# A change to a kernel

A Trainium2 kernel in raw Bass. Each change is traced through the code before it is run; then its result is given, and at the end why.

## The inputs

From the reference program:

~~~python
kernel_name = 'mk_lm_tower_d1_tok_ids768_r4_bd8a55'
~~~

The reference program's inputs, by name, type and shape:

~~~text
x: int32 [16, 128]
itok_BS_0_15: int32 [16, 128]
itok_BS_0_3: int32 [16, 128]
itok_BS_0_9999: int32 [16, 128]
itok_BS_0_2047: int32 [16, 128]
fside_BS_age_tau: float32 [16, 128]
fside_BS_delays_tau: float32 [16, 128]
L0_tok_word_table: float32 [8000, 192]
L0_tok_modalities_table: float32 [16, 192]
L0_tok_seg_table: float32 [4, 192]
L0_tok_npi_table: float32 [2500, 192]
L0_tok_posi_table: float32 [512, 192]
L0_tok_age_w: float32 [1, 191]
L0_tok_age_b: float32 [191]
L0_tok_age_w0: float32 [1, 1]
L0_tok_age_b0: float32 [1]
L0_tok_delay_w: float32 [1, 191]
L0_tok_delay_b: float32 [191]
L0_tok_delay_w0: float32 [1, 1]
L0_tok_delay_b0: float32 [1]
L0_tok_ln_gamma: float32 [192]
L0_tok_ln_beta: float32 [192]
L0_attn_qkv_w: float32 [576, 192]
L0_attn_qkv_b: float32 [576]
L0_attn_proj_w: float32 [192, 192]
L0_attn_proj_b: float32 [192]
L0_attn_q_norm_w: float32 [16]
L0_attn_k_norm_w: float32 [16]
L0_ffn_ln_w: float32 [192]
L0_ffn_w_router: float32 [192, 16]
L0_ffn_wi: float32 [16, 192, 768]
L0_ffn_wo: float32 [16, 768, 192]
~~~

## The kernel

This version passes the check below. Parts that the changes do not touch are left out, as marked.

~~~python
from contextlib import ExitStack
import concourse.bass as bass
from concourse import mybir
F32 = mybir.dt.float32
BF16 = mybir.dt.bfloat16
I32 = mybir.dt.int32
U32 = mybir.dt.uint32
ALU = mybir.AluOpType
ACT = mybir.ActivationFunctionType
AX = mybir.AxisListType.X
P = 128
NSEQ = 16
D = 192
HALF = D // 2
HEADS = 12
HD = D // HEADS
GROUPS = 3
CHUNKS = HEADS // GROUPS
HPAD = 32
NE = 16
CAP = 64
FF = 768
FC = FF // P
SLOTS = NSEQ * CAP
SPLIT = SLOTS // P
NLISTS = NE * SPLIT
WCOL = 2 * FF + FC * D
GW = GROUPS * HPAD
MODAL_V, SEG_V, WORD_V, NPI_V, POS_V = 16, 4, 8000, 2500, 512
T2V = D - 1
NPAIR = NSEQ // 2
NBLK = (NSEQ * P - NE) // P + NE
ROW = 2 * D + 1
BIG = float(1 << 20)
# ... lines 35 to 41 left out
SHARED = 5512
ARENA_FIRST = 10
def tower_kernel(nc, t, out):
    assert NBLK == 31
    ctx = ExitStack()
    with ctx:
        def sb(name, shape, dt=F32):
            return ctx.enter_context(nc.sbuf_tensor(name, shape, dt))
        sems = {}
        def sem(name):
            if name not in sems:
                sems[name] = ctx.enter_context(nc.semaphore("s_" + name))
            return sems[name]
        weights = sb("weights", [P, NE * WCOL])
        w_by_expert = weights[:, :].rearrange("p (e c) -> p e c", e=NE)
        shared = sb("shared", [P, SHARED])
# ... lines 58 to 67 left out
        share_b = carver(shared, 0, SHARED)
# ... lines 69 to 73 left out
        qk_pad = [arena(2 * HEADS * HPAD) for _ in range(2)]
# ... lines 75 to 77 left out
        qT = [arena(HEADS * P) for _ in range(2)]
        v_aug = [arena(HEADS * (HD + 1)) for _ in range(2)]
        h_all = arena(NSEQ * D)
        oT = [arena(2 * P) for _ in range(2)]
        nT = oT
        probsT = [share_a(HEADS * P) for _ in range(2)]
        row = [share_a(ROW) for _ in range(2)]
        h1 = [share_a(D) for _ in range(2)]
        x2 = [share_a(D) for _ in range(2)]
        o_sb = [share_a(D) for _ in range(2)]
        grow = [share_b(ROW) for _ in range(4)]
        gT = [share_b(2 * P) for _ in range(2)]
        hid = [share_b(FF) for _ in range(2)]
        hidT = [share_b(FC * P) for _ in range(2)]
        res = [share_b(D) for _ in range(2)]
        ident = sb("ident", [P, P])
        identb = sb("identb", [P, 3, P], BF16)
        guard16 = [sb(f"guard16{u}", [P, HEADS], BF16) for u in range(2)]
        guardT = [sb(f"guardT{u}", [HEADS, P], BF16) for u in range(2)]
# ... lines 97 to 113 stand in the diff
        small = [sb(f"small{u}", [P, 160]) for u in range(2)]
        ms_qk = sb("ms_qk", [P, 2, 2 * HEADS])
        rs_qk = sb("rs_qk", [P, 2, 2 * HEADS])
# ... lines 117 to 119 left out
        top_i = [sb(f"top_i{u}", [P, 8], U32) for u in range(2)]
        onehot16 = [sb(f"onehot16{u}", [P, NE], BF16) for u in range(2)]
        total = sb("total", [P, NE])
        tokens = sb("tokens", [P, NLISTS])
        tok_col = [sb(f"tok_col{u}", [P, 1]) for u in range(2)]
        list_edge = sb("list_edge", [P, SPLIT])
        plan = shared[:, 1024:1424]
        blk_idx = sb("blk_idx", [P, NBLK])
        blk_pen = sb("blk_pen", [P, NBLK])
        blk_col = sb("blk_col", [P, NBLK], I32)
        blk_list = sb("blk_list", [P, NBLK], I32)
        gidx = [sb(f"gidx{k}", [P, 1], I32) for k in range(4)]
        oidx = [sb(f"oidx{u}", [P, 1], I32) for u in range(2)]
        psum = [ctx.enter_context(nc.psum_tensor(f"psum{u}", [P, 4, 512], F32)) for u in range(2)]
        psum_s = [psum[u][:, 0:3, :] for u in range(2)]
        psum_m = [psum[u][:, 3, :] for u in range(2)]
        def cols(tile, start, n):
            return tile[:, start:start + n]
        STATS, MV, RSTD1, MV2, RSTD2, MV3, RSTD3, SSQ, RSTDN = 0, 8, 10, 12, 14, 16, 18, 20, 22
        NMR1, NMR2, NMR3, STATS3, RSUM, TOP, NEGTOP, EXPS, ZSUM, ONEH, SCR = 24, 25, 26, 28, 72, 84, 92, 93, 109, 110, 126
        TOPF, PRIO, BASE, KEEP, DEST, SPLITNO = 144, 145, 146, 147, 148, 149
        pair_dram = nc.dram_tensor("pair_rows", [MODAL_V * SEG_V, D], F32).ap()
        rows = nc.dram_tensor("token_rows", [NSEQ * P, ROW], F32).ap()
        lists = nc.dram_tensor("expert_lists", [P * NLISTS, 1], F32).ap()
        def freed(eng, semaphore, value):
            if not isinstance(value, int) or value > 0:
                eng.wait_ge(semaphore, value)
        def seqs(i):
            return [(u, 2 * i + u) for u in range(2)]
        def phase_b(eng, blocks):
# ... lines 150 to 157 left out
            blocks(NBLK // 2 - 1, 0, both, ())
            blocks(NBLK // 2, 2, (0,), ())
        def next_blocks(q):
# ... lines 161 to 166 stand in the diff
            with eng.Fori(1, NPAIR - 3) as i:
                back(i, True, True, True)
            back(NPAIR - 3, True, True, True)
# ... lines 170 to 209 stand in the diff
                sp.dma_start(w_by_expert[:, e, 2 * FF:WCOL].rearrange("p (k f) -> p k f", k=FC),
                             t["wo"][e].rearrange("(k p) f -> p k f", p=P)).then_inc(sem("weights"), 16)
            def load_expert_at(e):
                at = e * WCOL
                sp.dma_start(weights[0:HALF, bass.ds(at, 2 * FF)].rearrange("p (k f) -> p k f", k=2),
                             t["wi"][bass.ds(e, 1), :, :].rearrange("o (k p) f -> p (o k) f", p=HALF)).then_inc(sem("weights"), 16)
                sp.dma_start(weights[:, bass.ds(at + 2 * FF, FC * D)].rearrange("p (k f) -> p k f", k=FC),
                             t["wo"][bass.ds(e, 1), :, :].rearrange("o (k p) f -> p (o k) f", p=P)).then_inc(sem("weights"), 16)
            def store_and_load(i, experts):
                for u, n in seqs(i):
                    sp.wait_ge(sem("out0"), n + 1)
                    sp.dma_start(out[bass.ds(n * P, P), :], x2[u]).then_inc(sem("out_plain"), 16)
                    sp.dma_start(rows[bass.ds(n * P, P), :], row[u]).then_inc(sem("out_plain"), 16)
                for e in experts:
                    load_expert_at(e)
            sp.wait_ge(sem("xn"), 2)
            for e in range(EARLY):
# ... lines 227 to 239 stand in the diff
        def _(pool):
            turn = {name: pool.alloc_register("turn_" + name) for name in ("idx4", "rp", "dest", "gidx", "res")}
            for name, first in (("idx4", 9), ("rp", 1), ("dest", 1), ("gidx", 9), ("res", 5)):
# ... lines 243 to 261 left out
            nc.gpsimd.iota(token_iota[:, :], [[P, NSEQ]], base=0, channel_multiplier=1,
                           allow_small_or_imprecise_dtypes=True).then_inc(sem("ident"), 1)
            nc.gpsimd.iota(list_edge[:, :], [[P, SPLIT]], base=P, channel_multiplier=0,
# ... lines 265 to 272 stand in the diff
                freed(pool, sem("summed"), 2 * i)
# ... lines 274 to 279 stand in the diff
                    ).then_inc(sem(f"gathered{u}"), 16)
            def power(i, src, made, done):
                for u, n in seqs(i):
                    pool.wait_ge(sem(made), n + 1)
                    G.tensor_tensor(cols(small[u], src[1], 1), cols(small[u], src[0], 1), mhalf[:, :], ALU.pow).then_inc(sem(done), 1)
            def embed(i):
                power(i, (MV + 1, RSTD1), "var1", "rstd1")
            def scale_shift(i):
                for u, n in seqs(i):
# ... lines 289 to 300 stand in the diff
                arrived("rp", n + 1)
                G.tensor_scalar(x2[u], row[u][:, 0:D], row[u][:, 2 * D:2 * D + 1], None, ALU.mult).then_inc(sem("rp_n"), 1)
                pool.wait_ge(sem("rp_n"), n + 1)
                G.tensor_tensor(x2[u], x2[u], row[u][:, D:2 * D], ALU.add).then_inc(sem("out0"), 1)
            def enlist(i, u):
# ... lines 306 to 309 left out
                ).then_inc(sem("listed"), 16)
            def start():
                for i in range(2):
# ... lines 313 to 321 stand in the diff
                enlist(i, 1)
                unrouted(i, 1)
            def back(i, with_front, with_tok, with_route):
                if with_tok:
                    embed(i + 2)
                if with_route:
# ... lines 328 to 344 stand in the diff
            def gather_rows(q, k0, us):
                for u in us:
# ... lines 347 to 350 left out
                    ).then_inc(sem(f"rows{k0 + u}"), 16)
# ... lines 352 to 363 left out
        def _(act):
            S = nc.scalar
            def normalize(dst, src, u, rstd, nmr):
                return S.activation(dst, src, ACT.Identity, scale=cols(small[u], rstd, 1), bias=cols(small[u], nmr, 1))
            def sines(i):
                for u, n in seqs(i):
                    r = turns[u].rearrange("p (k d) -> p k d", k=2)
                    a = terms[u][:, 4 * D:6 * D].rearrange("p (k d) -> p k d", k=2)
                    act.wait_ge(sem("reduced"), n + 1)
                    S.activation(a[:, :, 0:T2V], r[:, :, 0:T2V], ACT.Sin).then_inc(sem("sin"), 1)
# ... lines 374 to 378 left out
            def attn_in(i):
                for u, n in seqs(i):
                    act.wait_ge(sem("nmr2"), n + 1)
                    freed(act, sem("p_xT"), 2 * i)
                    normalize(xn[u], h_all[:, bass.ds(n * D, D)], u, RSTD2, NMR2).then_inc(sem("xn"), 1)
            def turn_x(i, u):
                act.wait_ge(sem("p_xT"), 2 * i + u + 1)
                S.copy(xT[u][0:HALF, :], psum_s[u][0:HALF, 2, 0:2 * P]).then_inc(sem("xT"), 1)
            def squared(i):
                for u, n in seqs(i):
# ... lines 389 to 400 stand in the diff
                S.copy(kT16[u][0:GW, :], psum_s[u][0:GW, 2, :]).then_inc(sem("kT16"), 1)
                act.wait_ge(sem("p_qT0"), n + 1)
                S.activation(qT16[u][0:GW, :], psum_s[u][0:GW, 1, :], ACT.Copy, scale=qk_scale[0:GW, 0:1]).then_inc(sem("qT16"), 1)
            def turn_qk(i, u):
                S.copy(kT[u][0:GW, :], psum_s[u][0:GW, 2, :])
                for g in range(GROUPS):
                    r = slice(g * HPAD, (g + 1) * HPAD)
                    last = S.activation(qT[u][r, :].rearrange("p (c g t) -> p c g t", c=CHUNKS, g=GROUPS)[:, :, g, :],
                                        psum_s[u][r, 1, :].rearrange("p (c t) -> p c t", c=CHUNKS), ACT.Copy, scale=qk_scale[r, 0:1])
# ... lines 410 to 416 stand in the diff
                    S.copy(nT[u][0:HALF, :], psum_m[u][0:HALF, 2 * P:4 * P]).then_inc(sem("nT"), 1)
            def exp_logits(i):
                for u, n in seqs(i):
                    act.wait_ge(sem("negtop"), n + 1)
                    act.wait_ge(sem("topi"), n + 1)
                    S.activation(cols(small[u], EXPS, NE), psum_m[u][:, LG:LG + NE], ACT.Exp,
                                 bias=cols(small[u], NEGTOP, 1), accum_out=cols(small[u], ZSUM, 1)).then_inc(sem("zsum"), 1)
            def exp_scores(i, u):
                act.wait_ge(sem("p_sT"), 2 * i + u + 1)
                S.activation(probsT[u], psum_s[u].rearrange("p b c -> p (b c)"), ACT.Exp).then_inc(sem("probs"), 1)
            def start():
# ... lines 428 to 430 left out
                sines(1)
                turn_x(0, 0)
# ... lines 433 to 443 stand in the diff
            def back(i, with_front, with_tok, with_route):
                turn_guard(i, 1)
                exp_scores(i, 0)
                if with_route:
# ... lines 448 to 468 stand in the diff
                if with_front:
                    turn_qk(i + 1, 0)
# ... lines 471 to 473 left out
                for u, n in seqs(i):
                    act.wait_ge(sem("nmr3"), n + 1)
                    freed(act, sem("out_plain"), 64 * i)
                    normalize(x2[u], h1[u], u, RSTD3, NMR3).then_inc(sem("x2"), 1)
# ... lines 478 to 486 stand in the diff
                    act.wait_ge(sem("b_gT"), 2 * q + u + 1)
                    S.copy(gT[u][0:HALF, :].rearrange("p (k c) -> p k c", k=2),
                           psum[u][0:HALF, 0:2, FF // 2:512]).then_inc(sem("gT"), 1)
            def relu(q, u):
                act.wait_ge(sem("b_hid"), 2 * q + u + 1)
                S.activation(hid[u].rearrange("p (k f) -> p k f", k=2), psum[u][:, 0:2, 0:FF // 2], ACT.Relu).then_inc(sem("hid"), 1)
# ... lines 493 to 502 left out
        def _(dve):
            V = nc.vector
# ... lines 505 to 538 stand in the diff
                for u, n in seqs(i):
                    freed(dve, sem("summed"), 2 * i)
                    for k in range(2):
                        V.scalar_tensor_tensor(a[u][:, k, :], t2v_w[:, k, :], tau[:, k, bass.ds(n, 1)], t2v_b[:, k, :],
                                               ALU.mult, ALU.add).then_inc(sem("arg"), 1)
                r = [turns[u].rearrange("p (k d) -> p k d", k=2) for u in range(2)]
                for u, n in seqs(i):
                    dve.wait_ge(sem("arg"), 2 * n + 2)
                    freed(dve, sem("sin"), 2 * i)
                    V.tensor_scalar(r[u], a[u], 1.0 / TWO_PI, ROUND, ALU.mult, ALU.add).then_inc(sem("turn0"), 1)
                for u, n in seqs(i):
                    dve.wait_ge(sem("turn0"), n + 1)
                    V.tensor_scalar(r[u], r[u], ROUND, None, ALU.subtract).then_inc(sem("turn1"), 1)
                for u, n in seqs(i):
                    x = a[u][:, :, 0:T2V]
                    dve.wait_ge(sem("turn1"), n + 1)
                    V.scalar_tensor_tensor(x, r[u][:, :, 0:T2V], -TWO_PI_HI, x, ALU.mult, ALU.add).then_inc(sem("turn2"), 1)
                for u, n in seqs(i):
                    x, y = a[u][:, :, 0:T2V], r[u][:, :, 0:T2V]
                    dve.wait_ge(sem("turn2"), n + 1)
                    V.scalar_tensor_tensor(y, y, -TWO_PI_LO, x, ALU.mult, ALU.add).then_inc(sem("turn3"), 1)
                for u, n in seqs(i):
                    y = r[u][:, :, 0:T2V]
                    dve.wait_ge(sem("turn3"), n + 1)
                    V.tensor_scalar(y, y, PI_BELOW, -PI_BELOW, ALU.min, ALU.max).then_inc(sem("reduced"), 1)
# ... lines 564 to 588 left out
                    V.tensor_reduce(h_of(u, n), terms[u].rearrange("p (k d) -> p d k", k=6), AX, ALU.add).then_inc(sem("summed"), 1)
# ... lines 590 to 614 left out
            def guard(i, u):
# ... lines 616 to 618 left out
                                ALU.max).then_inc(sem("guard"), 1)
# ... lines 620 to 622 left out
                    dve.wait_ge(sem("p_pv"), n + 1)
# ... lines 624 to 629 left out
            def residual(i):
                for u, n in seqs(i):
                    dve.wait_ge(sem("p_y"), n + 1)
                    freed(dve, sem("base"), 2 * i)
                    V.tensor_tensor(h1[u], psum_m[u][:, 0:D], h_of(u, n), ALU.add).then_inc(sem("h1"), 1)
                variance(i, lambda u, n: h1[u], "h1", "var3", STATS3, MV3, NORM_EPS, "3")
            def experts_in(i):
                for u, n in seqs(i):
                    s = small[u]
                    dve.wait_ge(sem("ssq"), n + 1)
                    V.tensor_scalar(cols(s, SSQ, 1), cols(s, SSQ + 1, 1), 1.0 / D, RMS_EPS, ALU.mult, ALU.add).then_inc(sem("ssq_e"), 1)
# ... lines 641 to 647 stand in the diff
                    if isinstance(i, int):
                        dve.wait_ge(sem("p_logit"), n + 1)
                    else:
                        dve.wait_ge(sem("p_logit"), logit_turn)
                        dve.reg_add(logit_turn, logit_turn, 1)
                    V.max(cols(small[u], TOP, 8), psum_m[u][:, LG:LG + NE]).then_inc(sem("top"), 1)
                for u, n in seqs(i):
                    s = small[u]
                    dve.wait_ge(sem("top"), n + 1)
                    V.tensor_scalar(cols(s, NEGTOP, 1), cols(s, TOP, 1), -1.0, None, ALU.mult).then_inc(sem("negtop"), 1)
# ... lines 658 to 667 left out
            def place(i):
# ... lines 669 to 672 left out
                    freed(dve, sem("listed"), 32 * i)
# ... lines 674 to 677 left out
                    dve.wait_ge(sem("total"), n + 1)
# ... lines 679 to 681 left out
                                           ALU.min, ALU.add).then_inc(sem("total"), 1)
# ... lines 683 to 700 left out
                for u, n in seqs(i):
                    s = small[u]
                    dve.wait_ge(sem("dest3"), n + 1)
                    V.scalar_tensor_tensor(cols(s, DEST, 1), cols(s, TOPF, 1), float(SPLIT), cols(s, DEST, 1), ALU.mult, ALU.add).then_inc(sem("dest4"), 1)
                for u, n in seqs(i):
                    dve.wait_ge(sem("dest4"), n + 1)
                    dve.wait_ge(sem("tokcol"), n + 1)
                    V.tensor_scalar(slot_i[u][:, :], cols(small[u], DEST, 1), float(NLISTS), None, ALU.subtract).then_inc(sem("dest"), 1)
            def start():
                reduce_args(0)
                sum_terms(0)
                shift(0, MV, RSTD1, NMR1, "1")
                second_norm(0)
# ... lines 714 to 729 stand in the diff
                if with_tok:
                    shift(i + 2, MV, RSTD1, NMR1, "1")
                if with_route:
                    place(i - 1)
                if with_front:
                    head_norm(i + 1)
# ... lines 736 to 741 stand in the diff
                shift(i, MV3, RSTD3, NMR3, "3")
                if with_front:
# ... lines 744 to 747 left out
            def planned(ins):
                steps[0] += 1
# ... lines 750 to 789 stand in the diff
                    j = 2 * q + u
                    at = dve.value_load(blk_list[0:1, bass.ds(j, 1)], min_val=0, max_val=NLISTS - 1)
                    if not isinstance(q, int) or q >= 2:
                        dve.wait_ge(sem(f"rows{k0 + u}"), 8 * (q - k0 // 2))
                    V.tensor_copy(gidx[k0 + u][:, :], tokens[:, bass.ds(at, 1)]).then_inc(sem("gidx"), 1)
            def blocks(q, k0, us, ahead):
# ... lines 796 to 798 left out
                    V.tensor_copy(hidT[u], psum[u][:, 2:4, :].rearrange("p b c -> p (b c)")[:, 0:FC * P]).then_inc(sem("hidT"), 1)
                for u in us:
                    j = 2 * q + u
                    at = dve.value_load(blk_list[0:1, bass.ds(j, 1)], min_val=0, max_val=NLISTS - 1)
                    freed(dve, sem(f"scattered{u}"), 16 * q)
                    V.tensor_tensor(oidx[u][:, :], tokens[:, bass.ds(at, 1)], blk_pen[:, bass.ds(j, 1)], ALU.add).then_inc(sem("oidx"), 1)
                    dve.wait_ge(sem("b_y"), j + 1)
                    dve.wait_ge(sem("oidx"), j + 1)
                    g = grow[k0 + u]
                    V.scalar_tensor_tensor(res[u], psum[u][:, 3, Y0:Y0 + D], g[:, 2 * D:2 * D + 1], g[:, D:2 * D],
# ... lines 809 to 814 stand in the diff
            T = nc.tensor
            def halves(dst, src, done):
                T.transpose(dst(0), src[:, 0:HALF], ident[:, :])
                T.transpose(dst(1), src[:, HALF:D], ident[:, :]).then_inc(sem(done), 1)
# ... lines 819 to 824 left out
            def turn_x(i, u):
                pe.wait_ge(sem("xn"), 2 * i + u + 1)
                freed(pe, sem("probs"), 2 * i + u - 1)
                halves(lambda k: psum_s[u][0:HALF, 2, k * P:(k + 1) * P], xn[u], "p_xT")
# ... lines 829 to 831 left out
                over_d(psum_s[u][:, 1, 0:D], xT[u], wqkv, 2 * D, D, True).then_inc(sem("p_qkv"), 1)
            def turn_qk(i, u):
                n = 2 * i + u
                pe.wait_ge(sem("qk"), n + 1)
                for c in range(CHUNKS):
                    last = T.transpose(psum_s[u][0:GW, 2, c * P:(c + 1) * P], k_pad(u)[:, c * GW:(c + 1) * GW], ident[:, :])
                last.then_inc(sem("p_kT"), 1)
                pe.wait_ge(sem("v"), n + 1)
                for c in range(CHUNKS):
                    last = T.transpose(psum_s[u][0:GW, 1, c * P:(c + 1) * P], qk_pad[u][:, c * GW:(c + 1) * GW], ident[:, :])
                last.then_inc(sem("p_qT0"), 1)
            def guard_scores(i, u):
# ... lines 844 to 846 left out
                pe.wait_ge(sem("qT"), n + 1)
                for h in range(HEADS):
                    c, g = divmod(h, GROUPS)
                    rows_ = slice(g * HPAD, g * HPAD + HD)
                    last = T.matmul(psum_s[u][:, g, c * P:(c + 1) * P], qT16[u][rows_, c * P:(c + 1) * P],
                                    kT16[u][rows_, c * P:(c + 1) * P], start=True, stop=True)
# ... lines 853 to 861 stand in the diff
                    while at < end:
# ... lines 863 to 868 stand in the diff
                last.then_inc(sem("p_sT"), 1)
            def attend(i, u):
                pe.wait_ge(sem("probs"), 2 * i + u + 1)
                freed(pe, sem("total"), 2 * i + 1 if not isinstance(i, int) or i else 0)
# ... lines 873 to 875 left out
                last.then_inc(sem("p_pv"), 1)
# ... lines 877 to 887 left out
                over_d(psum_m[u][:, LG:LG + NE], nT[u], wrout, 0, NE, False).then_inc(sem("p_logit"), 1)
            def places(i, u):
# ... lines 890 to 893 left out
                T.matmul(psum_m[u][:, LG + 2 * NE:LG + 3 * NE], identb[:, 1, :], onehot16[u][:, :], start=True, stop=True).then_inc(sem("p_prio"), 1)
# ... lines 895 to 899 left out
            def route(i):
                for stage in (turn_n, logits, places):
                    for u in range(2):
# ... lines 903 to 929 stand in the diff
                    turn_qk(i + 1, 1)
                project(i, 0)
# ... lines 932 to 937 left out
            pe.wait_ge(sem("ones"), 6)
            pe.wait_ge(sem("const"), 16 * N_CONST)
            phase_a(start, pe, back, route)
            pe.wait_ge(sem("blk_col"), 1)
# ... lines 942 to 961 left out
                    freed(pe, sem("res"), 2 * q)
# ... lines 963 to 966 left out
                    pe.wait_ge(sem("hidT"), 2 * q + u + 1)
# ... lines 968 to 973 left out
            pe.wait_ge(sem("weights"), 32 * NE)
            phase_b(pe, blocks)
def kernel(**inputs):
    import numpy as np
    import concourse.bacc as bacc
    from concourse.bass_utils import run_bass_kernel_spmd
# ... lines 980 to 985 stand in the diff
        "word_table": a[tok + "word_table"],
        "npi_table": a[tok + "npi_table"],
# ... lines 988 to 1008 stand in the diff
         for k, v in arrays.items()}
    out = nc.dram_tensor("tower_out", [NSEQ * P, D], F32, kind="ExternalOutput").ap()
# ... lines 1011 to 1013 left out
~~~

## The check

Each version is built for the chip and then run in the instruction-level simulator with its race detector on. The run must end, and the outputs must be finite and agree with the reference within bounds. A version can fail by a data race, a semaphore race, a deadlock, NaN or inf, wrong values, a read of memory that it has not written, or a refusal by the build. The simulator fills memory that was never written with NaN and refuses most reads of bytes that still belong to an earlier tile. The race detector takes semaphore waits and drains, with what follows from them, as order. Queue order serves between TensorE's matmuls and transposes, except in the row-tile case below; on another engine it does not order a compute instruction's write after an earlier compute instruction's read, whatever the distance. It also counts as data races, when nothing orders them, two engines on one PSUM bank and 32-partition quadrant, reads included; two matmuls from different row tiles of one tiling mode into one bank and quadrant; and two Pool instructions in which different Q7 cores both read or both write the same 16 partitions, the cores being counted from each operand's start partition. A wait on an engine's compute instruction covers its earlier compute instructions. Most reads of SBUF or PSUM bytes last written under another tensor's name are refused, padding included.

## Change 1, to the kernel above

~~~diff
--- before.py
+++ after.py
@@ -97,17 +97,16 @@
         wqkv = sb("wqkv", [HALF + 1, 2, 3 * D])
         wproj = sb("wproj", [HALF + 1, 2, D])
         wrout = sb("wrout", [HALF, 2, NE])
-        gamma_bc = sb("gamma_bc", [P, D])
-        beta_bc = sb("beta_bc", [P, D])
-        lnw_bc = sb("lnw_bc", [P, D])
-        t2v_w = sb("t2v_w", [P, 2, D])
-        t2v_b = sb("t2v_b", [P, 2, D])
+        vectors = sb("vectors", [P, 7, D])
+        t2v_w, t2v_b = vectors[:, 0:2, :], vectors[:, 2:4, :]
+        gamma_bc, beta_bc, lnw_bc = (vectors[:, k, :] for k in (4, 5, 6))
         tau = sb("tau", [P, 2, NSEQ])
         ids = sb("ids", [P, NSEQ, 4], I32)
         pair_table = shared[0:MODAL_V * SEG_V, 0:2 * D]
         rawid = shared[:, 2 * D:2 * D + 5 * NSEQ].bitcast(I32).rearrange("p (k n) -> p k n", k=5)
         wrapped = shared[:, 2 * D + 5 * NSEQ:2 * D + 10 * NSEQ].rearrange("p (k n) -> p k n", k=5)
-        qk_scale = sb("qk_scale", [P, 2])
+        qk_norm = sb("qk_norm", [GW, 2])
+        qk_scale = sb("qk_scale", [GW, 1])
         mhalf = sb("mhalf", [P, 1])
         expert_iota = sb("expert_iota", [P, NE])
         token_iota = sb("token_iota", [P, NSEQ])
@@ -161,6 +160,8 @@
             if isinstance(q, int) and q >= NBLK // 2 - 1:
                 return (0,) if q == NBLK // 2 - 1 else ()
             return (0, 1)
+        def further(i):
+            return not isinstance(i, int) or i + 3 < NPAIR
         def phase_a(start, eng, back, route):
             start()
             back(0, True, True, False)
@@ -170,40 +171,31 @@
             back(NPAIR - 2, True, False, True)
             back(NPAIR - 1, False, False, True)
             route(NPAIR - 1)
+        assert ARENA_FIRST - 4 == NPAIR - 2
         EARLY = 4
-        N_CONST = 19
+        N_CONST = 6
         LG = 0
         Y0 = 256
         block = ctx.enter_context(nc.Block())
         @block.sync
         def _(sp):
-            def const(dst, src):
-                sp.dma_start(dst, src).then_inc(sem("const"), 16)
-            const(pair_table[:, 0:D], t["modal_table"].unsqueeze(1).broadcast_to([MODAL_V, SEG_V, D]))
-            for m in range(MODAL_V):
-                sp.dma_start(pair_table[m * SEG_V:(m + 1) * SEG_V, D:2 * D], t["seg_table"]).then_inc(sem("seg"), 16)
-            const(rawid[:, :, :], t["ids"].rearrange("k p n -> p k n"))
-            const(tau[:, :, :], t["taus"].rearrange("k p n -> p k n"))
-            for k, a in enumerate(("age", "delay")):
-                for tile, x, x0 in ((t2v_w, "_w", "_w0"), (t2v_b, "_b", "_b0")):
-                    const(tile[:, k, 0:T2V], t[a + x].partition_broadcast(P))
-                    const(tile[:, k, T2V:D], t[a + x0].partition_broadcast(P))
-            const(gamma_bc[:, :], t["ln_gamma"].partition_broadcast(P))
-            const(beta_bc[:, :], t["ln_beta"].partition_broadcast(P))
-            const(lnw_bc[:, :], t["ln_w"].partition_broadcast(P))
-            sp.wait_ge(sem("memset"), 3)
-            const(wqkv[0:HALF, :, :], t["qkv_wT"].rearrange("(k p) f -> p k f", p=HALF))
-            const(wqkv[HALF:HALF + 1, 1, :], t["qkv_b"].unsqueeze(0))
-            const(wproj[0:HALF, :, :], t["proj_wT"].rearrange("(k p) f -> p k f", p=HALF))
-            const(wproj[HALF:HALF + 1, 1, :], t["proj_b"].unsqueeze(0))
-            const(wrout[:, :, :], t["w_router"].rearrange("(k p) f -> p k f", p=HALF))
-            for g in range(P // HPAD):
-                for j, name in enumerate(("q_norm_w", "k_norm_w")):
-                    sp.dma_start(qk_scale[g * HPAD:g * HPAD + HD, j:j + 1], t[name].unsqueeze(1)).then_inc(sem("qkw"), 16)
+            def load(name, dst, src):
+                sp.dma_start(dst, src).then_inc(sem(name), 16)
+            load("raw_ids", rawid[:, :, :], t["ids"].rearrange("k p n -> p k n"))
+            load("pair_parts", pair_table[:, 0:D], t["modal_table"].unsqueeze(1).broadcast_to([MODAL_V, SEG_V, D]))
+            load("pair_parts", pair_table[:, D:2 * D], t["seg_table"].unsqueeze(0).broadcast_to([MODAL_V, SEG_V, D]))
+            load("vectors", tau[:, :, :], t["taus"].rearrange("k p n -> p k n"))
+            load("vectors", vectors[:, :, :], t["vectors"].partition_broadcast(P))
+            sp.wait_ge(sem("pair_sum"), 1)
+            load("pair_stored", pair_dram, pair_table[:, 0:D])
+            load("const", wqkv[0:HALF, 0, :], t["qkv_wT"][0:HALF, :])
+            load("const", wqkv[0:HALF + 1, 1, :], t["qkv_wT"][HALF:D + 1, :])
+            load("const", wproj[0:HALF, 0, :], t["proj_wT"][0:HALF, :])
+            load("const", wproj[0:HALF + 1, 1, :], t["proj_wT"][HALF:D + 1, :])
+            load("const", wrout[:, :, :], t["w_router"].rearrange("(k p) f -> p k f", p=HALF))
+            load("const", qk_norm[:, :], t["qk_norm"])
             sp.wait_ge(sem("zeroed"), 1)
-            sp.dma_start(lists.rearrange("(p q) o -> p (q o)", p=P), tokens[:, :]).then_inc(sem("lists0"), 16)
-            sp.wait_ge(sem("pair_sum"), 1)
-            sp.dma_start(pair_dram, pair_table[:, 0:D]).then_inc(sem("pair_stored"), 16)
+            load("lists0", lists.rearrange("(p q) o -> p (q o)", p=P), tokens[:, :])
             def load_expert(e):
                 sp.dma_start(w_by_expert[0:HALF, e, 0:2 * FF].rearrange("p (k f) -> p k f", k=2),
                              t["wi"][e].rearrange("(k p) f -> p k f", p=HALF)).then_inc(sem("weights"), 16)
@@ -227,13 +219,19 @@
                 load_expert_at(e)
             with sp.Fori(0, ARENA_FIRST - EARLY) as i:
                 store_and_load(i, [i + EARLY])
-            for i in range(ARENA_FIRST - EARLY, NPAIR):
-                store_and_load(i, [])
+            sp.wait_ge(sem("summed"), NSEQ)
+            load_expert(ARENA_FIRST)
+            store_and_load(NPAIR - 2, [])
+            sp.wait_ge(sem("p_sT"), NSEQ)
+            for e in range(ARENA_FIRST + 1, NE - 2):
+                load_expert(e)
+            sp.wait_ge(sem("p_logit"), NSEQ)
+            load_expert(NE - 2)
+            load_expert(NE - 1)
+            store_and_load(NPAIR - 1, [])
             sp.wait_ge(sem("out_plain"), 32 * NSEQ)
             sp.wait_ge(sem("listed"), 16 * NSEQ)
             sp.dma_start(tokens[:, :], lists.rearrange("(p q) o -> p (q o)", p=P)).then_inc(sem("tokens"), 16)
-            for e in range(ARENA_FIRST, NE):
-                load_expert(e)
             sp.wait_ge(sem("scattered0"), 16 * ((NBLK + 1) // 2))
             sp.wait_ge(sem("scattered1"), 16 * (NBLK // 2))
         @block.gpsimd
@@ -265,8 +263,8 @@
                            allow_small_or_imprecise_dtypes=True).then_inc(sem("ident"), 1)
             nc.gpsimd.iota(blk_idx[:, :], [[1, NBLK]], base=0, channel_multiplier=0,
                            allow_small_or_imprecise_dtypes=True).then_inc(sem("ident"), 1)
-            pool.wait_ge(sem("pair_stored"), 16)
-            pool.wait_ge(sem("lists0"), 16)
+            for u in range(2):
+                nc.gpsimd.memset(qT[u][0:GW, :], 0.0).then_inc(sem("zeros"), 1)
             G = nc.gpsimd
             def gather_tables(i, u):
                 n = 2 * i + u
@@ -274,6 +272,8 @@
                 G.tensor_copy(idx4[u][:, :], ids[:, bass.ds(n, 1), :].rearrange("p a k -> p (a k)")).then_inc(sem("idx4"), 1)
                 arrived("idx4", n + 1)
                 for k, table in enumerate((t["word_table"], t["npi_table"], t["posi_table"], pair_dram)):
+                    if k == 3 and isinstance(i, int) and n == 0:
+                        pool.wait_ge(sem("pair_stored"), 16)
                     G.indirect_dma_start(
                         out=terms[u][:, k * D:(k + 1) * D], out_offset=None, in_=table,
                         in_offset=bass.IndirectOffsetOnAxis(ap=idx4[u][:, k:k + 1], axis=0),
@@ -289,12 +289,12 @@
                     h = h_all[:, bass.ds(n * D, D)]
                     pool.wait_ge(sem("ident"), 7)
                     pool.wait_ge(sem("ln1a"), n + 1)
-                    G.tensor_tensor(h, h, gamma_bc[:, :], ALU.mult).then_inc(sem("ln1b"), 1)
+                    G.tensor_tensor(h, h, gamma_bc, ALU.mult).then_inc(sem("ln1b"), 1)
                 for u, n in seqs(i):
                     h = h_all[:, bass.ds(n * D, D)]
                     pool.wait_ge(sem("ident"), 7)
                     pool.wait_ge(sem("ln1b"), n + 1)
-                    G.tensor_tensor(h, h, beta_bc[:, :], ALU.add).then_inc(sem("h"), 1)
+                    G.tensor_tensor(h, h, beta_bc, ALU.add).then_inc(sem("h"), 1)
                 power(i, (MV2 + 1, RSTD2), "var2", "rstd2")
             def unrouted(i, u):
                 n = 2 * i + u
@@ -313,9 +313,12 @@
                     for u in range(2):
                         gather_tables(i, u)
                     embed(i)
+                    if i == 0:
+                        pool.wait_ge(sem("vectors"), 32)
                     scale_shift(i)
                 for u in range(2):
                     gather_tables(2, u)
+                pool.wait_ge(sem("lists0"), 16)
             def route(i):
                 unrouted(i, 0)
                 enlist(i, 0)
@@ -328,17 +331,17 @@
                     route(i - 1)
                 if with_tok:
                     scale_shift(i + 2)
-                if not isinstance(i, int) or i + 3 < NPAIR:
+                if further(i):
                     gather_tables(i + 3, 0)
-                    gather_tables(i + 3, 1)
                 power(i, (MV3 + 1, RSTD3), "var3", "rstd3")
                 for u, n in seqs(i):
                     pool.wait_ge(sem("x2"), n + 1)
                     G.tensor_tensor(row[u][:, D:2 * D], x2[u], h1[u], ALU.add).then_inc(sem("base"), 1)
                 power(i, (SSQ, RSTDN), "ssq_e", "rstdn")
+                if further(i):
+                    gather_tables(i + 3, 1)
             pool.wait_ge(sem("g"), 3)
             pool.wait_ge(sem("ids"), 2)
-            pool.wait_ge(sem("const"), 16 * N_CONST)
             phase_a(start, pool, back, route)
             pool.wait_ge(sem("listed"), 16 * NSEQ)
             pool.wait_ge(sem("out_plain"), 32 * NSEQ)
@@ -389,12 +392,12 @@
                     act.wait_ge(sem("p_qkv"), n + 1)
                     freed(act, sem("ssqk0"), 2 * i)
                     S.activation(squares[u], psum_s[u][:, 0, 0:2 * D], ACT.Square).then_inc(sem("sq"), 1)
-            def values(i):
-                for u, n in seqs(i):
-                    act.wait_ge(sem("p_qkv"), n + 1)
-                    freed(act, sem("p_pv"), 2 * i)
-                    S.copy(v_aug[u].rearrange("p (h d) -> p h d", d=HD + 1)[:, :, 0:HD],
-                           psum_s[u][:, 1, 0:D].rearrange("p (h d) -> p h d", d=HD)).then_inc(sem("v"), 1)
+            def values(i, u):
+                n = 2 * i + u
+                act.wait_ge(sem("p_qkv"), n + 1)
+                freed(act, sem("p_pv"), n - 1 if not isinstance(i, int) or i else 0)
+                S.copy(v_aug[u].rearrange("p (h d) -> p h d", d=HD + 1)[:, :, 0:HD],
+                       psum_s[u][:, 1, 0:D].rearrange("p (h d) -> p h d", d=HD)).then_inc(sem("v"), 1)
             def turn_16(i, u):
                 n = 2 * i + u
                 act.wait_ge(sem("p_kT"), n + 1)
@@ -410,7 +413,7 @@
                 last.then_inc(sem("qT"), 1)
             def turn_guard(i, u):
                 act.wait_ge(sem("p_guardT"), 2 * i + u + 1)
-                S.activation(guardT[u][:, :], psum_s[u][0:HEADS, 0, 0:P], ACT.Copy, scale=-1.0).then_inc(sem("guardT"), 1)
+                S.activation(guardT[u][:, :], psum_m[u][0:HEADS, 2 * P:3 * P], ACT.Copy, scale=-1.0).then_inc(sem("guardT"), 1)
             def turn_n(i):
                 for u, n in seqs(i):
                     act.wait_ge(sem("p_nT"), n + 1)
@@ -433,11 +436,15 @@
                 turn_x(0, 1)
                 ln1(1)
                 squared(0)
-                values(0)
+                values(0, 0)
+                values(0, 1)
+                act.wait_ge(sem("qk_scale"), 1)
+                act.wait_ge(sem("zeros"), 4)
                 for u in range(2):
                     turn_16(0, u)
                     turn_qk(0, u)
                 turn_guard(0, 0)
+                sines(2)
             def route(i):
                 turn_n(i)
                 exp_logits(i)
@@ -448,21 +455,19 @@
                     turn_n(i - 1)
                 if with_front:
                     attn_in(i + 1)
-                if with_tok:
-                    sines(i + 2)
                 exp_scores(i, 1)
                 if with_front:
                     turn_x(i + 1, 0)
+                    turn_x(i + 1, 1)
                 if with_route:
                     exp_logits(i - 1)
-                if with_front:
-                    turn_x(i + 1, 1)
                 if with_tok:
                     ln1(i + 2)
                 if with_front:
                     squared(i + 1)
-                    values(i + 1)
+                    values(i + 1, 0)
                     turn_16(i + 1, 0)
+                    values(i + 1, 1)
                 for u, n in seqs(i):
                     act.wait_ge(sem("p_oT"), n + 1)
                     S.copy(oT[u][0:HALF, :], psum_m[u][0:HALF, 2 * P:4 * P]).then_inc(sem("oT"), 1)
@@ -478,9 +483,8 @@
                 for u, n in seqs(i):
                     act.wait_ge(sem("x2"), n + 1)
                     S.activation(o_sb[u], x2[u], ACT.Square, accum_out=cols(small[u], SSQ + 1, 1)).then_inc(sem("ssq"), 1)
-            act.wait_ge(sem("const"), 16 * N_CONST)
-            act.wait_ge(sem("qk_part"), 4)
-            act.wait_ge(sem("zeros"), 4)
+                if further(i):
+                    sines(i + 3)
             phase_a(start, act, back, route)
             def turn_rows(q, us, u):
                 if u in us:
@@ -505,34 +509,29 @@
             logit_turn = dve.alloc_register("turn_logit")
             dve.reg_mov(logit_turn, 1)
             for u in range(2):
-                V.memset(qk_pad[u], 0.0).then_inc(sem("zeros"), 1)
-                V.memset(qT[u][0:GW, :], 0.0).then_inc(sem("zeros"), 1)
                 for tile in (xT[u], oT[u]):
                     V.memset(tile[HALF:HALF + 1, :], 1.0).then_inc(sem("ones"), 1)
                 V.memset(v_aug[u].rearrange("p (h d) -> p h d", d=HD + 1)[:, :, HD:HD + 1], 1.0).then_inc(sem("ones"), 1)
             V.memset(tokens[:, :], 0.0).then_inc(sem("zeroed"), 1)
             V.memset(total[:, :], 0.0).then_inc(sem("total"), 1)
-            V.memset(qk_scale[:, :], 0.0).then_inc(sem("memset"), 1)
-            V.memset(wqkv[HALF:HALF + 1, 0, :], 0.0).then_inc(sem("memset"), 1)
-            V.memset(wproj[HALF:HALF + 1, 0, :], 0.0).then_inc(sem("memset"), 1)
-            dve.wait_ge(sem("const"), 16 * N_CONST)
-            dve.wait_ge(sem("seg"), 16 * MODAL_V)
-            pt = pair_table
-            V.tensor_tensor(pt[:, 0:D], pt[:, 0:D], pt[:, D:2 * D], ALU.add).then_inc(sem("pair_sum"), 1)
-            for k, rows in enumerate((WORD_V, NPI_V, POS_V, MODAL_V, SEG_V)):
+            dve.wait_ge(sem("raw_ids"), 16)
+            tables = list(enumerate((WORD_V, NPI_V, POS_V, MODAL_V, SEG_V)))
+            for k, rows in tables:
                 V.tensor_scalar(wrapped[:, k, :], rawid[:, k, :], 0.0, float(rows), ALU.is_lt, ALU.mult).then_inc(sem("wrap"), 1)
-                dve.wait_ge(sem("wrap"), 3 * k + 1)
+            for k, rows in tables:
+                dve.wait_ge(sem("wrap"), k + 1)
                 V.tensor_tensor(wrapped[:, k, :], wrapped[:, k, :], rawid[:, k, :], ALU.add).then_inc(sem("wrap"), 1)
-                dve.wait_ge(sem("wrap"), 3 * k + 2)
+            for k, rows in tables:
+                dve.wait_ge(sem("wrap"), len(tables) + k + 1)
                 V.tensor_scalar(wrapped[:, k, :], wrapped[:, k, :], 0.0, float(rows - 1), ALU.max, ALU.min).then_inc(sem("wrap"), 1)
-            dve.wait_ge(sem("wrap"), 15)
+            dve.wait_ge(sem("wrap"), 3 * len(tables))
             V.tensor_copy(ids[:, :, 0:3], wrapped[:, 0:3, :].rearrange("p k n -> p n k")).then_inc(sem("ids"), 1)
             V.scalar_tensor_tensor(ids[:, :, 3], wrapped[:, 3, :], float(SEG_V), wrapped[:, 4, :], ALU.mult, ALU.add).then_inc(sem("ids"), 1)
-            dve.wait_ge(sem("qkw"), 16 * 8)
-            for g in range(P // HPAD):
-                a = qk_scale[g * HPAD:g * HPAD + HD, :]
-                V.scalar_tensor_tensor(a[:, 0:1], a[:, 0:1], HD ** -0.5, a[:, 1:2], ALU.mult, ALU.mult).then_inc(sem("qk_part"), 1)
-            dve.wait_ge(sem("qk_part"), 4)
+            dve.wait_ge(sem("pair_parts"), 32)
+            V.tensor_tensor(pair_table[:, 0:D], pair_table[:, 0:D], pair_table[:, D:2 * D], ALU.add).then_inc(sem("pair_sum"), 1)
+            for u in range(2):
+                V.memset(qk_pad[u], 0.0).then_inc(sem("zeros"), 1)
+            dve.wait_ge(sem("vectors"), 32)
             dve.wait_ge(sem("ident"), 7)
             def reduce_args(i):
                 a = [terms[u][:, 4 * D:6 * D].rearrange("p (k d) -> p k d", k=2) for u in range(2)]
@@ -641,7 +640,7 @@
                 for u, n in seqs(i):
                     dve.wait_ge(sem("rstdn"), n + 1)
                     freed(dve, sem("out_plain"), 64 * i)
-                    V.scalar_tensor_tensor(row[u][:, 0:D], x2[u], cols(small[u], RSTDN, 1), lnw_bc[:, :],
+                    V.scalar_tensor_tensor(row[u][:, 0:D], x2[u], cols(small[u], RSTDN, 1), lnw_bc,
                                            ALU.mult, ALU.mult).then_inc(sem("normed"), 1)
             def choose(i):
                 for u, n in seqs(i):
@@ -714,16 +713,19 @@
                 reduce_args(1)
                 sum_terms(1)
                 shift(1, MV, RSTD1, NMR1, "1")
+                dve.wait_ge(sem("const"), 16 * N_CONST)
+                V.scalar_tensor_tensor(qk_scale[:, :], qk_norm[:, 0:1], HD ** -0.5, qk_norm[:, 1:2], ALU.mult, ALU.mult).then_inc(sem("qk_scale"), 1)
+                dve.wait_ge(sem("zeros"), 4)
                 head_norm(0)
                 guard(0, 0)
                 guard(0, 1)
                 second_norm(1)
+                reduce_args(2)
             def route(i):
                 choose(i)
                 place(i)
             def back(i, with_front, with_tok, with_route):
                 if with_tok:
-                    reduce_args(i + 2)
                     sum_terms(i + 2)
                 if with_route:
                     choose(i - 1)
@@ -736,6 +738,8 @@
                 attended(i)
                 if with_tok:
                     second_norm(i + 2)
+                if further(i):
+                    reduce_args(i + 3)
                 residual(i)
                 if with_front:
                     guard(i + 1, 0)
@@ -750,40 +754,26 @@
                 ins.then_inc(sem("plan"), 1)
                 dve.wait_ge(sem("plan"), steps[0])
             dve.wait_ge(sem("total"), NSEQ + 1)
-            dve.wait_ge(sem("out_plain"), 32 * NSEQ)
-            dve.wait_ge(sem("listed"), 16 * NSEQ)
-            big = shared[:, 0:NBLK * NE].rearrange("p (j e) -> p j e", e=NE)
-            big2 = shared[:, 512:512 + NBLK * NE].rearrange("p (j e) -> p j e", e=NE)
-            nb, cum, ones, excl = (cols(plan, a, NE) for a in (16, 32, 48, 64))
-            jrow, ej, within, length, q0, q1 = (cols(plan, 112 + 32 * a, NBLK) for a in range(6))
-            nblk = cols(plan, 304, 1)
-            k8 = shared[:, 0:8 * NE].rearrange("p (e k) -> p e k", k=8)
-            planned(V.memset(ones, 1.0))
-            for k in range(NSEQ * CAP // P):
-                planned(V.tensor_scalar(k8[:, :, k], total[:, :], float(k * P), None, ALU.is_gt))
-            planned(V.tensor_reduce(nb, k8, AX, ALU.add))
-            planned(V.tensor_tensor_scan(cum, ones, nb, 0.0, ALU.mult, ALU.add))
-            planned(V.tensor_tensor(excl, cum, nb, ALU.subtract))
-            planned(V.tensor_scalar(nblk, cum[:, NE - 1:NE], 1.0, None, ALU.subtract))
-            planned(V.tensor_scalar(jrow, blk_idx[:, :], nblk, None, ALU.min))
+            big, big2 = (shared[:, 512 * k:512 * k + NBLK * NE].rearrange("p (j e) -> p j e", e=NE) for k in range(2))
+            nb, cum, ones = (cols(plan, a, NE) for a in (16, 32, 48))
+            nth, ej, before, within, length, late = (cols(plan, 112 + 32 * a, NBLK) for a in range(6))
+            over_k = shared[:, 1536:1536 + NE * SPLIT].rearrange("p (e k) -> p e k", k=SPLIT)
             def over(v):
                 return v.unsqueeze(1).broadcast_to([P, NBLK, NE])
-            planned(V.tensor_tensor(big, over(cum), jrow.unsqueeze(2).broadcast_to([P, NBLK, NE]), ALU.is_le))
+            planned(V.memset(ones, 1.0))
+            planned(V.scalar_tensor_tensor(over_k, total[:, :].unsqueeze(2).broadcast_to([P, NE, SPLIT]), float(P),
+                                           list_edge[:, :].unsqueeze(1).broadcast_to([P, NE, SPLIT]), ALU.add, ALU.is_gt))
+            planned(V.tensor_reduce(nb, over_k, AX, ALU.add))
+            planned(V.tensor_tensor_scan(cum, ones, nb, 0.0, ALU.mult, ALU.add))
+            planned(V.tensor_scalar(nth, blk_idx[:, :], 1.0, cum[:, NE - 1:NE], ALU.add, ALU.min))
+            planned(V.tensor_tensor(big, over(cum), nth.unsqueeze(2).broadcast_to([P, NBLK, NE]), ALU.is_lt))
             planned(V.tensor_reduce(ej, big, AX, ALU.add))
             planned(V.tensor_scalar(blk_col[:, :], ej, float(WCOL), None, ALU.mult))
-            V.tensor_copy(plan[:, 399:400], ones[:, 0:1]).then_inc(sem("blk_col"), 1)
-            planned(V.tensor_tensor(big, over(expert_iota[:, :]), ej.unsqueeze(2).broadcast_to([P, NBLK, NE]), ALU.is_equal))
-            planned(V.tensor_tensor(big2, big, over(excl), ALU.mult))
-            planned(V.tensor_reduce(within, big2, AX, ALU.add))
-            planned(V.tensor_tensor(big2, big, over(total[:, :]), ALU.mult))
-            planned(V.tensor_reduce(length, big2, AX, ALU.add))
-            planned(V.tensor_tensor(within, jrow, within, ALU.subtract))
+            V.tensor_copy(cols(plan, 399, 1), ones[:, 0:1]).then_inc(sem("blk_col"), 1)
+            planned(V.tensor_tensor(big2, big, over(nb), ALU.mult))
+            planned(V.tensor_reduce(before, big2, AX, ALU.add))
+            planned(V.scalar_tensor_tensor(within, nth, 1.0, before, ALU.subtract, ALU.subtract))
             planned(V.scalar_tensor_tensor(blk_list[:, :], ej, float(SPLIT), within, ALU.mult, ALU.add))
-            planned(V.tensor_scalar(within, within, float(P), token_iota[:, 0:1], ALU.mult, ALU.add))
-            planned(V.tensor_tensor(q0, within, length, ALU.is_ge))
-            planned(V.tensor_tensor(q1, blk_idx[:, :], jrow, ALU.is_gt))
-            planned(V.tensor_tensor(q0, q0, q1, ALU.add))
-            planned(V.tensor_scalar(blk_pen[:, :], q0, BIG, None, ALU.mult))
             dve.wait_ge(sem("tokens"), 16)
             def pick_rows(q, k0, us):
                 for u in us:
@@ -809,6 +799,14 @@
                                            ALU.mult, ALU.add).then_inc(sem("res"), 1)
             pick_rows(0, 0, (0, 1))
             pick_rows(1, 2, (0, 1))
+            planned(V.tensor_tensor(big, over(expert_iota[:, :]), ej.unsqueeze(2).broadcast_to([P, NBLK, NE]), ALU.is_equal))
+            planned(V.tensor_tensor(big2, big, over(total[:, :]), ALU.mult))
+            planned(V.tensor_reduce(length, big2, AX, ALU.add))
+            planned(V.tensor_scalar(within, within, float(P), token_iota[:, 0:1], ALU.mult, ALU.add))
+            planned(V.tensor_tensor(within, within, length, ALU.is_ge))
+            planned(V.tensor_tensor(late, blk_idx[:, :], nth, ALU.is_ge))
+            planned(V.tensor_tensor(within, within, late, ALU.add))
+            planned(V.tensor_scalar(blk_pen[:, :], within, BIG, None, ALU.mult))
             phase_b(dve, blocks)
         @block.tensor
         def _(pe):
@@ -853,9 +851,9 @@
                 last.then_inc(sem("p_guard"), 1)
             def turn_guard(i, u):
                 pe.wait_ge(sem("guard"), 2 * i + u + 1)
-                T.matmul(psum_s[u][0:HEADS, 0, 0:P], guard16[u][:, :], identb[:, 2, :], start=True, stop=True).then_inc(sem("p_guardT"), 1)
+                T.matmul(psum_m[u][0:HEADS, 2 * P:3 * P], guard16[u][:, :], identb[:, 2, :], start=True, stop=True).then_inc(sem("p_guardT"), 1)
             def scores_T(i, u):
-                pe.wait_ge(sem("guardT"), 2 * i + u + 1)
+                pe.wait_ge(sem("guard"), 2 * i + u + 1)
                 flat = psum_s[u].rearrange("p b c -> p (b c)")
                 for c in range(CHUNKS):
                     at, end = c * GROUPS * P, (c + 1) * GROUPS * P
@@ -863,6 +861,9 @@
                         to = min(end, (at // 512 + 1) * 512)
                         T.matmul(flat[:, at:to], kT[u][0:GW, c * P:(c + 1) * P], qT[u][0:GW, at:to], start=at % 512 == 0, stop=False)
                         at = to
+            def subtract_guard(i, u):
+                pe.wait_ge(sem("guardT"), 2 * i + u + 1)
+                flat = psum_s[u].rearrange("p b c -> p (b c)")
                 for h in range(HEADS):
                     last = T.matmul(flat[:, h * P:(h + 1) * P], identb[0:HEADS, 2, h:h + 1].broadcast_to([HEADS, P]),
                                     guardT[u][:, :], start=False, stop=h % 4 == 3)
@@ -903,27 +904,31 @@
                         stage(i, u)
             def back(i, with_front, with_tok, with_route):
                 scores_T(i, 0)
+                subtract_guard(i, 0)
+                turn_guard(i, 1)
                 if with_route:
                     turn_n(i - 1, 0)
+                scores_T(i, 1)
+                subtract_guard(i, 1)
+                if with_route:
                     turn_n(i - 1, 1)
-                turn_guard(i, 1)
-                scores_T(i, 1)
+                if with_front:
+                    turn_x(i + 1, 0)
                 if with_route:
                     logits(i - 1, 0)
                     logits(i - 1, 1)
                 if with_front:
-                    turn_x(i + 1, 0)
+                    turn_x(i + 1, 1)
                     qkv(i + 1, 0)
                 if with_route:
                     places(i - 1, 0)
                     places(i - 1, 1)
                 if with_front:
-                    turn_x(i + 1, 1)
                     qkv(i + 1, 1)
                 attend(i, 0)
+                if with_front:
+                    turn_qk(i + 1, 0)
                 attend(i, 1)
-                if with_front:
-                    turn_qk(i + 1, 0)
                 turn_o(i, 0)
                 turn_o(i, 1)
                 if with_front:
@@ -980,6 +985,9 @@
     a = {k: np.asarray(v) for k, v in inputs.items()}
     tok = "L0_tok_"
     ids = [a["x"], a["itok_BS_0_9999"], a["itok_BS_0_2047"], a["itok_BS_0_15"], a["itok_BS_0_3"]]
+    qk_norm = np.zeros((GROUPS, HPAD, 2), a["L0_attn_q_norm_w"].dtype)
+    qk_norm[:, :HD, 0] = a["L0_attn_q_norm_w"]
+    qk_norm[:, :HD, 1] = a["L0_attn_k_norm_w"]
     arrays = {
         "ids": np.stack([x.T for x in ids]),
         "taus": np.stack([a["fside_BS_age_tau"].T, a["fside_BS_delays_tau"].T]),
@@ -988,21 +996,16 @@
         "posi_table": a[tok + "posi_table"],
         "modal_table": a[tok + "modalities_table"],
         "seg_table": a[tok + "seg_table"],
-        "ln_gamma": a[tok + "ln_gamma"],
-        "ln_beta": a[tok + "ln_beta"],
-        "qkv_wT": a["L0_attn_qkv_w"].T,
-        "qkv_b": a["L0_attn_qkv_b"],
-        "proj_wT": a["L0_attn_proj_w"].T,
-        "proj_b": a["L0_attn_proj_b"],
-        "q_norm_w": a["L0_attn_q_norm_w"],
-        "k_norm_w": a["L0_attn_k_norm_w"],
-        "ln_w": a["L0_ffn_ln_w"],
+        "vectors": np.concatenate([a[tok + x].reshape(-1) for x in (
+            "age_w", "age_w0", "delay_w", "delay_w0", "age_b", "age_b0", "delay_b", "delay_b0", "ln_gamma", "ln_beta",
+        )] + [a["L0_ffn_ln_w"]]).reshape(7, D),
+        "qkv_wT": np.concatenate([a["L0_attn_qkv_w"].T, a["L0_attn_qkv_b"][None]]),
+        "proj_wT": np.concatenate([a["L0_attn_proj_w"].T, a["L0_attn_proj_b"][None]]),
+        "qk_norm": qk_norm.reshape(GW, 2),
         "w_router": a["L0_ffn_w_router"],
         "wi": a["L0_ffn_wi"],
         "wo": a["L0_ffn_wo"],
     }
-    for k in ("age", "delay"):
-        arrays |= {k + x: a[tok + k + x].reshape(-1) for x in ("_w", "_b", "_w0", "_b0")}
     arrays = {"in_" + k: np.ascontiguousarray(v) for k, v in arrays.items()}
     nc = bacc.Bacc("TRN2", target_bir_lowering=False, num_devices=1)
     t = {k[3:]: nc.dram_tensor(k, v.shape, mybir.dt.from_np(v.dtype), kind="ExternalInput").ap()
~~~

### Trace

1. Hunks in order.
   - Vector constants merge into `vectors`; `qk_scale` shrinks to [GW,1] and `qk_norm` is added.
   - `further(i)` and an assert are added, and N_CONST goes from 19 to 6.
   - SP loads are regrouped under `raw_ids`, `pair_parts`, `vectors`, `const`. The `memset` waits go.
   - Experts 10..15 load earlier, behind `summed`, `p_sT`, `p_logit`.
   - Pool zeroes `qT`, waits `pair_stored` and `lists0` later, and splits `gather_tables(i+3, ·)`.
   - ACT: `values(i, u)` per sequence, `turn_guard` reads psum_m, `sines` moves one pair ahead, `turn_x` is reordered.
   - DVE: set-up is reordered, `reduce_args` moves one pair ahead, and the planner is rewritten. It loses its `out_plain` and `listed` waits, and part of it moves behind `pick_rows`.
   - PE: `turn_guard` writes psum_m, `scores_T` is split, and the order in `back` changes.
   - Host: packed arrays.

2. Set-up counts. `const` loads: wqkv 2, wproj 2, wrout 1, qk_norm 1, so 6 = N_CONST. `vectors` gets tau and vectors, 32, which DVE and Pool wait for. `wrap`: the first loop reaches 5, the second waits k+1 and reaches 10, the third waits 5+k+1 and reaches 15, and `ids` waits 15. `zeros`: two from Pool, two from DVE, and both readers wait for all 4. The host order age_w, age_w0, delay_w, delay_w0, the b's, gamma, beta, ln_w fills rows 0..6 as the slices expect.

3. Removed memsets. `wqkv[HALF:HALF+1, 0, :]` and the same row of `wproj` were zeroed; now nothing writes them, since the loads cover `[0:HALF, 0]` and `[0:HALF+1, 1]`. Does `over_d(..., True)` read HALF+1 rows for k=0? Lines 819 to 824 are left out, so this stays open.

4. Guard in psum_m. PE `turn_guard(i, 1)` writes psum_m[1] columns 256:384 after `guard` 2i+2. DVE's `residual(i-1)` precedes its guard in program order, so its read of that bank is covered. ACT copies the bank, and the next PE write to psum_m[1] is `turn_n(i-1, 1)`, after `subtract_guard(i, 1)`, which waits `guardT` 2i+2. For u=0, `turn_n(i-1, 0)` follows `subtract_guard(i, 0)`. The bank is safe both ways.

5. `scores_T` no longer waits for `guardT`. Are kT and qT written? It waits `guard`, which follows `p_guard`, and `guard_scores` waits `sem("qT")`; ACT's kT copy precedes that increment. Those waits order it.

6. Early sines. Start does pairs 0, 1, 2; `back(0)` adds 3; Fori i=1..4 adds 4..7; `back(5)` has 5+3=8, so nothing. `reduce_args(i+3)` waits `summed` 2(i+3), already reached by `sum_terms(i+2)`, and `sin` 2(i+3), reached by ACT at the end of `back(i-1)`. No cycle.

7. `values(i+1, 0)` waits `p_pv` ≥ 2i+1, which is `attend(i, 0)`. PE then runs `turn_qk(i+1, 0)`, needing `v` 2i+3, and only then `attend(i, 1)`. ACT's `values(i+1, 1)` waits 2i+2, after `turn_16(i+1, 0)`. This progresses. ACT's `turn_x(i+1, 1)` waits PE, whose `logits(i-1)` need only nT, already copied.

8. Arena loads. SP stores pairs 0..5, waits `summed` 16, loads expert 10, stores pair 6, waits `p_sT` 16, loads 11..13, waits `p_logit` 16, loads 14 and 15, then stores pair 7. `x2` of pair 7 needs `out_plain` 448, which is pairs 0..6, so no deadlock. The arena's exact offsets sit partly in left-out lines 69 to 77; the visible order puts v_aug, h_all and oT last, which suits the last gate.

9. The planner's scratch. `big` is shared columns 0:496, `big2` 512:1008, `plan` 1024:1424, `over_k` 1536:1792. Does dropping `out_plain` and `listed` expose rows still being stored? The first visible share_a tiles are two probsT of 1536 columns. If share_a starts at 0, like share_b, rows and x2 lie from 3072 on. The probsT reads by `attend(7)` precede `attended(7)` on DVE, through `p_pv`. The first part of the planner is then harmless.

10. The planner's second part. DVE now runs
   `pick_rows(0, 0, (0, 1))`
   `pick_rows(1, 2, (0, 1))`
   and afterwards `planned(V.tensor_tensor(big, over(expert_iota[:, :]), ej..., ALU.is_equal))` and seven more. What does `pick_rows` release? It writes `gidx[0..3]` and increments `gidx`. Pool's `gather_rows` fetches token rows by an indirect DMA, incrementing `rows{k0 + u}`. The destination is `grow`, from `share_b = carver(shared, 0, SHARED)`. ROW is 385, so with share_b carved from 0 the tiles are 0:385, 385:770, 770:1155, 1155:1540.

11. Overlap by number. `big` 0:496 lies on grow[0] and grow[1]. `big2` 512:1008 lies on grow[1] and grow[2]. `ej` is plan column 144, shared 1168:1199, in grow[3]. `within` is plan 208, shared 1232. `length` and `late` follow at 1264 and 1296, all in grow[3]. The share_b tiles total 1540+512+1536+1536+384 = 5508 of 5512, so there is no unused low region for scratch.

12. Does anything hold the gathers back until the last `planned` step? Pool waits `listed` and `out_plain`, both about phase A, then its gather code with `gidx`. The inner lines 347 to 350 and 352 to 363 are left out and unchanged. In the earlier version `gidx` was raised after every planner step, so it sufficed. Now `gidx` 1 is raised before `big` is rewritten. DVE's `plan` waits order only DVE with itself; no visible DVE wait for `rows0..3` comes before the planner tail. The DMA write into grow[0] and DVE's write of `big` have no order.

13. Consequence of the overlap. DVE may write expert masks over a fetched token row, or the gather may overwrite `ej` and `within` before `length` and `blk_pen` are formed. Even where timing hides this, the detector sees two unordered accesses to the same SBUF bytes. The new formulas themselves are consistent: `nth` = min(j+1, cum), `big` = cum < nth gives the expert, `before` sums nb of earlier experts, and `within` = nth−1−before.

14. Weighing. The unordered pair in steps 10 to 12 holds on every schedule from the printed order. The unwritten weight row of step 3 would be met earlier but rests on unseen lines, so it ranks second. A data race between the row gathers into `grow` and the planner's tail in `shared` is the forecast.

Verdict before the run: it fails with a data race (chance of passing: 7 in 100).

### Result

The version failed with a data race.

~~~text
RaceCondition: Single-core race (core 0)
WRITE(shared) without proper synchronization with prior op WRITE(shared) that updates s_rows0 to 16, but this WRITE only waited on s_rows0 >= 0. The prior op is SDMA packets on SWDGE queue 0 (qPoolDynamic) engines 0,1,2,3,4,5,6,7,8,9,10,11,12,13,14,15 (#80 on engine 0).
Prior Instruction I-656 :  PL DMACopy out=[dt.float32@shared_set:[[5512, 128], [1, 385]]] in=[dt.float32@token_rows_set:[[385, 2048], [1, 385]], dt.int32@gidx0_set:[[1, 128], [1, 1]], R[Pool_last_index_654]] queue=qPoolDynamic mode=Copy oob_is_err=True cce_op=AluOpType.bypass single_packet=False ant_dge_precooked=False  update:S[s_rows0]+=16
Current Instruction I-2734 : DVE TensorTensor out=[dt.float32@shared_set:[[5512, 128], [1, 496]]] in=[dt.float32@expert_iota_set:[[16, 128], [0, 31], [1, 16]], dt.float32@shared_set+1168:[[5512, 128], [1, 31], [0, 16]]] op=AluOpType.is_equal  update:S[s_plan]++1
~~~

## Trying a fix

Steps 10 to 12 found this: I-656 gathers 385 columns into grow[0]; I-2734 writes big's 496 without waiting on s_rows0. The tail needs all scratch, including ej at 1168, outside grow. vectors is free after phase A; tiles above grow may still be storing or reused by ACT.

~~~diff
--- before.py
+++ after.py
@@ -123,5 +123,5 @@
         tok_col = [sb(f"tok_col{u}", [P, 1]) for u in range(2)]
         list_edge = sb("list_edge", [P, SPLIT])
-        plan = shared[:, 1024:1424]
+        plan = vectors[:, :, :].rearrange("p k d -> p (k d)")
         blk_idx = sb("blk_idx", [P, NBLK])
         blk_pen = sb("blk_pen", [P, NBLK])
@@ -755,5 +755,5 @@
                 dve.wait_ge(sem("plan"), steps[0])
             dve.wait_ge(sem("total"), NSEQ + 1)
-            big, big2 = (shared[:, 512 * k:512 * k + NBLK * NE].rearrange("p (j e) -> p j e", e=NE) for k in range(2))
+            big, big2 = (cols(plan, 304 + k * NBLK * NE, NBLK * NE).rearrange("p (j e) -> p j e", e=NE) for k in range(2))
             nb, cum, ones = (cols(plan, a, NE) for a in (16, 32, 48))
             nth, ej, before, within, length, late = (cols(plan, 112 + 32 * a, NBLK) for a in range(6))
@@ -770,5 +770,5 @@
             planned(V.tensor_reduce(ej, big, AX, ALU.add))
             planned(V.tensor_scalar(blk_col[:, :], ej, float(WCOL), None, ALU.mult))
-            V.tensor_copy(cols(plan, 399, 1), ones[:, 0:1]).then_inc(sem("blk_col"), 1)
+            V.tensor_copy(cols(plan, 0, 1), ones[:, 0:1]).then_inc(sem("blk_col"), 1)
             planned(V.tensor_tensor(big2, big, over(nb), ALU.mult))
             planned(V.tensor_reduce(before, big2, AX, ALU.add))
~~~

The tail touches no grow bytes. Small plan columns end at 304, big at 800 and big2 at 1296, within 7 * 192 = 1344. Pool's gamma_bc and beta_bc reads precede rstdn, DVE's own reads precede total, and DVE waits for both. over_k finishes before gidx. The main risks are a left-out reader of vectors or plan, and a second fault hidden behind the first, such as the unwritten weight rows of step 3. Chance of passing: 82 in 100.

The patched version passed the check.

The run confirms that the row gathers no longer meet the planner's tail; the patched version was not run on a chip. The patch cures the fault, adds no wait, and keeps the tail behind `pick_rows`. It gives up only the packed constants' contents, dead by then. The forecast's "Small plan columns end at 304" is one too high: `late` ends at 112 + 160 + 31 = 303, so `big` still starts clear of it.

## Why change 1 failed

The deciding rule, from the check, is that semaphore waits and drains give order. The Trainium skill's DMA page likewise gives only the completion semaphore as ordering. Before the change every planner step preceded `pick_rows`, so `gidx` ordered the overlap. A chip would be exposed too: masks could overwrite a fetched row, or a gather into `grow[3]` could overwrite `ej`. Not run.

The trace in hindsight. The forecast was right. Steps 10 to 12 decided it.

One number is false. Step 9 says "`over_k` 1536:1792"; SPLIT is 1024 / 128 = 8, so NE * SPLIT is 128 and the range is 1536:1664. Nothing rested on it.

Step 3's doubt about the unwritten row of `wqkv` and `wproj` is settled: the patched version also never writes it and no read was refused. Step 9 guessed where `share_a` starts, a left-out line. The patched version leaves only `over_k` of the planner's scratch in `shared`, so its pass does not test that guess for `big`, `big2` and `plan`. Step 12 rested partly on the left-out gather lines, which the message bears out.

To carry over. When planner work moves behind the step that releases a DMA gather, map its scratch columns against the gather's destination in the shared buffer. For each overlap, either the planner's last use of those bytes is ordered before the release, or its first use, a write, comes after the gather has landed and the fetched rows have been read, or one of the two, the scratch or the gather's destination, moves off the other to bytes whose earlier uses are already ordered and which nothing in flight touches. A wait on the gather's semaphore alone would order the two writes here, but the planner would still overwrite rows not yet used, and would read `ej` after the gather into `grow[3]` had replaced it.
